# A change to a kernel

A Trainium2 kernel in Tile. Each change is traced through the code before it is run; then its result is given, and at the end why.

## The kernel

This version passes the check below.

~~~python
from collections import defaultdict
from contextlib import ExitStack
import concourse.bass as bass
import concourse.tile as tile
from concourse import mybir
from concourse.bass import ts
from concourse.masks import make_identity
from concourse._compat import with_exitstack
FP = mybir.dt.float32
FR = mybir.dt.float32r
AF = mybir.ActivationFunctionType
ALU = mybir.AluOpType
AX = mybir.AxisListType
EPS = 1e-5
BIG = 1e30
P = 128
T = 512
C = 512
DH = 16
H = C // DH
W = DH + 1
NB = T // P
NC = C // P
NG = H // 4
WIDTH = H * W + 32 - W + 1
STEPS = 6
MM = 1.0
TR = 0.15
M1 = 0.27
S_SETS = [[(3, 0, 512)], [(0, 384, 128), (2, 0, 384)], [(1, 0, 256)]]
S_DIAG = [(384, 512), (256, 512), (128, 256)]
ST_SETS = [[(0, 0, 512)], [(3, 0, 128), (1, 128, 384)], [(2, 0, 256)]]
class InOrder:
    def __init__(self, tc, engine):
        self.tc, self.engine = tc, engine
    def __getattr__(self, name):
        f = getattr(self.engine, name)
        def call(*args, **kwargs):
            return self.tc.keep_in_program_order(f(*args, **kwargs))
        return call
class Block:
    def __init__(self, tc, ctx, a):
        self.tc, self.a = tc, a
        nc = self.nc = tc.nc
        self.pe = InOrder(tc, nc.tensor)
        self.dve = InOrder(tc, nc.vector)
        self.act = InOrder(tc, nc.scalar)
        self.pool = InOrder(tc, nc.gpsimd)
        self.sp = InOrder(tc, nc.sync)
        self.B = a["x"].shape[0]
        self.F = a["wd"].shape[0]
        self.NF = self.F // P
        pool = lambda name, **k: ctx.enter_context(tc.tile_pool(name=name, **k))
        self.const = pool("const", bufs=1)
        self.work = pool("work", bufs=2)
        self.small = pool("small", bufs=5)
        self.dram = pool("dram", bufs=1, space=bass.MemoryType.DRAM)
        self.ps_s = pool("ps_s", bufs=1, space=bass.MemoryType.PSUM)
        self.ps_t = pool("ps_t", bufs=1, space=bass.MemoryType.PSUM)
        self.ps_av = pool("ps_av", bufs=1, space=bass.MemoryType.PSUM)
        self.ps_d = pool("ps_d", bufs=3, space=bass.MemoryType.PSUM)
        self.todo = defaultdict(list)
        self.step = 0
        self.exact = False
        for name in "xts xns xnts x1s x2ts ks qs mxs nms pts avs ots ocs rcs wts hts wfs yas xrs pieces".split():
            setattr(self, name, {})
        self.constants()
    def tile(self, shape, tag, bufs=None, pool=None, dtype=FP):
        kw = {} if bufs is None else {"bufs": bufs}
        return (pool or self.work).tile(shape, dtype, tag=tag, name=tag, **kw)
    def psum(self, name):
        return self.ps_d.tile([P, 512], FP, tag="d", name=name)
    def later(self, steps, f, *args):
        self.todo[self.step + steps].append((f, args))
    def constants(self):
        nc, a, con = self.nc, self.a, self.const
        for tb in range(NB):
            self.load_x(0, tb, ("x", "xr")[tb // 2], 2)
        ncol = sum(n for _, n in a["cols"][1])
        cols = con.tile([P, ncol], FP, tag="cols", name="cols")
        self.sp.dma_start(out=cols, in_=a["cols"][0])
        self.col, at = {}, 0
        for name, n in a["cols"][1]:
            self.col[name] = cols[:, at : at + n]
            at += n
        turn = con.tile([P, 2, T], FP, tag="turn", name="turn")
        self.cos, self.sin = turn[:, 0, :], turn[:, 1, :]
        nc.scalar.dma_start(out=turn, in_=a["turn"])
        for half in range(2):
            self.load_w(0, "q", half)
        for tb in range(NB):
            self.load_x(1, tb, "x1", 4)
        for half in range(2):
            self.load_w(0, "k", half)
        self.ident = con.tile([P, P], FP, tag="ident", name="ident")
        make_identity(nc, self.ident)
        self.neghalf = con.tile([P, 1], FP, tag="neghalf", name="neghalf")
        nc.gpsimd.memset(self.neghalf, -0.5)
        self.row = {}
        for name in ("bo", "dscale"):
            self.row[name] = con.tile([P, C], FP, tag=name, name=name)
            nc.scalar.dma_start(out=self.row[name], in_=a[name].partition_broadcast(P))
        self.gh = con.tile([P, self.NF], FP, tag="gh", name="gh")
        self.gu = con.tile([P, self.NF], FP, tag="gu", name="gu")
        self.mask = con.tile([P, 2 * P], FP, tag="mask", name="mask")
        nc.gpsimd.memset(self.mask, 0.0)
        for i in range(2):
            m = self.mask[:, ts(i, P)]
            nc.gpsimd.affine_select(
                out=m, in_=m, compare_op=ALU.is_ge, fill=-BIG, base=0, pattern=[[-1, P]], channel_multiplier=1
            )
        self.v17 = []
        for i in range(2):
            t = con.tile([P, NB, WIDTH], FP, tag=f"v17_{i}", name=f"v17_{i}")
            nc.gpsimd.memset(t, 0.0)
            nc.gpsimd.memset(t[:, :, DH : H * W : W], 1.0)
            self.v17.append(t)
        self.one = con.tile([P, P], FR, tag="one", name="one")
        nc.vector.memset(self.one.bitcast(FP), 1.0)
        self.qd, self.kd, self.od, self.rd = [], [], [], []
        for par in range(2):
            for c in range(NC):
                self.qd.append(self.dram.tile([P, 2, T], FP, tag=f"qd{par}{c}", name="qd"))
                self.kd.append(self.dram.tile([2, P, T], FP, tag=f"kd{par}{c}", name="kd"))
                self.od.append(self.dram.tile([8 * 32, T], FP, tag=f"od{par}{c}", name="od"))
                self.rd.append(self.dram.tile([8, T], FP, tag=f"rd{par}{c}", name="rd"))
        self.wgs = self.dram.tile([self.NF, P, 2, NC, P], FP, tag="wgs", name="wgs")
        self.wds = self.dram.tile([self.F, C], FP, tag="wds", name="wds")
        self.wd = con.tile([P, self.NF, C], FR, tag="wd", name="wd")
        self.xn1 = self.dram.tile([P, NC, T], FP, tag="xn1", name="xn1")
        self.odd = con.tile([P, 2 * self.NF], FP, tag="odd", name="odd")
        self.flag = con.tile([1, 1], mybir.dt.int32, tag="flag", name="flag")
        self.ones = con.tile([P, 1], FP, tag="ones", name="ones")
        nc.vector.memset(self.ones, 1.0)
    def load_checks(self):
        a, n = self.a, 2 * NC * P
        ht = self.tile([P, self.NF, T], "ht", bufs=1).rearrange("p f t -> p (f t)")
        xl = self.tile([P, NC, T], "xntfl", bufs=1).rearrange("p c t -> p (c t)")
        places = [ht[:, ts(i, n)] for i in range(self.NF * T // n)] + [xl[:, ts(i, n)] for i in range(NC * T // n)]
        small = [tag for tag, k in (("oc", 4), ("q2", 3), ("kh", 3), ("kl", 3)) for _ in range(k)]
        self.wgu0, self.wd0 = [], []
        def load(f):
            w = places.pop() if 3 <= f < self.NF - 1 else self.tile([P, n], "wf", bufs=3)
            self.sp.dma_start(out=w, in_=a["wgu"][f].rearrange("p w c j -> p (w c j)"))
            self.wgu0.append(w)
        for f in range(self.NF - 1):
            load(f)
        for f in range(self.NF):
            tag = small.pop()
            w = self.tile([P, C], tag, bufs=4 if tag == "oc" else 3)
            self.sp.dma_start(out=w, in_=a["wd"][ts(f, P), :])
            self.wd0.append(w)
        self.load_last = lambda: load(self.NF - 1)
    def check_weights(self):
        def check(i, w, r):
            self.act.copy(r, w)
            self.dve.scalar_tensor_tensor(w, w, 1.0, r, ALU.mult, ALU.not_equal, accum_out=self.odd[:, i : i + 1])
        def gate_up(f):
            if f == 1:
                self.load_last()
            w = self.wgu0[f]
            check(f, w, self.tile(list(w.shape), "pt", bufs=4, dtype=FR))
        def down(f):
            check(self.NF + f, self.wd0[f], self.wd[:, f, :])
        def total():
            n = self.small.tile([P, 1], FP, tag="ln_ve", name="odd_sum")
            self.dve.reduce_sum(out=n, in_=self.odd, axis=AX.X)
            p = self.psum("pm")
            self.pe.matmul(p[0:1, 0:1], n, self.ones, start=True, stop=True)
            self.dve.tensor_copy(self.flag, p[0:1, 0:1])
        return [lambda f=f, g=g: g(f) for g in (gate_up, down) for f in range(self.NF)] + [total]
    def load_x(self, b, tb, tag="x", bufs=2):
        t = self.tile([P, C], tag, bufs=bufs)
        self.sp.dma_start(out=t, in_=self.a["x"][b, ts(tb, P), :])
        self.xts[b, tb] = t
    def load_w(self, b, name, half):
        t = self.tile([P, NC, C // 2] if name in "qk" else [P, NC // 2, C], "w", bufs=4)
        self.sp.dma_start(out=t, in_=self.a["w" + name][half])
        self.wts[b, name, half] = t
    def load_xn1(self):
        t = self.xnts["a", 1] = self.tile([P, NC, T], "xnta", bufs=1)
        self.sp.dma_start(out=t, in_=self.xn1)
    def stats(self, src):
        st = self.small.tile([P, 6], FP, tag="ln_st", name="ln_st")
        mv = self.small.tile([P, 2], FP, tag="ln_mv", name="ln_mv")
        ve = self.small.tile([P, 1], FP, tag="ln_ve", name="ln_ve")
        rstd = self.small.tile([P, 1], FP, tag="ln_rstd", name="ln_rstd")
        shift = self.small.tile([P, 1], FP, tag="ln_sh", name="ln_sh")
        self.dve.bn_stats(out=st, in_=src)
        self.dve.bn_aggr(out=mv, in_=st)
        self.dve.tensor_scalar_add(ve, mv[:, 1:2], EPS)
        self.pool.tensor_tensor(rstd, ve, self.neghalf, ALU.pow)
        self.pool.tensor_scalar(shift, mv[:, 0:1], rstd, -1.0, ALU.mult, ALU.mult)
        return rstd, shift
    def scaled(self, out, src, mr):
        self.act.activation(out, src, AF.Identity, bias=mr[1], scale=mr[0])
    def turn(self, tiles, key, tb, to, big):
        st = {}
        def go(c):
            if c == 0:
                st["p"] = self.psum("px")
            self.pe.transpose(st["p"][:, ts(c, P)], tiles[key, tb][:, ts(c, P)], self.ident)
            if c == NC - 1:
                del tiles[key, tb]
                p = st["p"].rearrange("p (c t) -> p c t", c=NC)
                if big == "xntf" and self.exact:
                    if tb == 0:
                        to[key] = [self.tile([P, NC, T], big + i, bufs=1, dtype=FR) for i in ("", "l")]
                    hi, lo = (t[:, :, ts(tb, P)] for t in to[key])
                    self.act.copy(hi, p)
                    self.dve.tensor_tensor(lo, p, hi, ALU.subtract)
                    return
                if tb == 0:
                    to[key] = self.tile([P, self.NF if big == "ht" else NC, T], big, bufs=1)[:, 0:NC, :]
                self.act.copy(to[key][:, :, ts(tb, P)], p)
        return [(TR, lambda c=c: go(c)) for c in range(NC)]
    def product(self, name, n, lhs, rhs, tail, cost=MM):
        st = {}
        def go(i):
            if i == 0:
                st["p"] = self.psum(name)
            self.pe.matmul(st["p"], lhs(i), rhs(i), start=(i == 0), stop=(i == n - 1))
            if i == n - 1:
                tail(st["p"])
        return [(cost, lambda i=i: go(i)) for i in range(n)]
    def norm_1(self, b, tb):
        xt = self.xts.pop((b, tb))
        mr = self.stats(xt)
        def rest():
            xn = self.tile([P, C], "xn", bufs=2)
            self.scaled(xn, xt, mr)
            self.xns[("a", b), tb] = xn
            if tb + 2 < NB:
                self.load_x(b, tb + 2)
        return rest
    def v_block(self, b, tb):
        def tail(p):
            self.act.copy(
                self.v17[b % 2][:, tb, 0 : H * W].rearrange("p (h w) -> p h w", w=W)[:, :, 0:DH],
                p.rearrange("p (h d) -> p h d", d=DH),
            )
        return self.product("pv", NC, lambda c: self.xnts["a", b][:, c, ts(tb, P)], lambda c: self.wts[b, "v", c // 2][:, c % 2, :], tail)
    def fold_bias(self):
        bo = self.row["bo"]
        def tail(p):
            self.dve.tensor_tensor(bo, p, bo, ALU.add)
        return self.product(
            "po",
            NC,
            lambda c: self.col["bv"][:, c : c + 1].to_broadcast([P, P]),
            lambda c: self.wts[-1, "o", c // 2][:, c % 2, :],
            tail,
        )
    def qk_block(self, b, name, c):
        bias = self.col["b" + name]
        st = {}
        def tail(p):
            ya = st["a"] = self.tile([P, T], "ya", bufs=1)
            ys = st["s"] = self.tile([P, T], "ys", bufs=1)
            for h in range(2):
                i, o = slice(64 * h, 64 * h + 64), slice(64 - 64 * h, 128 - 64 * h)
                self.act.activation(ys[o, :], p[i, :], AF.Identity, bias=bias[i, c : c + 1])
            self.dve.scalar_tensor_tensor(ya, p, bias[:, c : c + 1], self.cos, ALU.add, ALU.mult)
            self.pool.tensor_tensor(ys, ys, self.sin, ALU.mult)
        def rest():
            ya, ys = st["a"], st["s"]
            self.dve.tensor_tensor(ya, ya, ys, ALU.add)
            hi, lo = st["y"] = [self.tile([P, T], n, bufs=2, dtype=FR) for n in ("yh", "yl")]
            self.act.copy(hi, ya)
            self.pool.tensor_tensor(lo, ya, hi, ALU.subtract)
        def store():
            i = (b % 2) * NC + c
            for part, y in enumerate(st["y"]):
                if name == "q":
                    d = self.qd[i][:, part, :].rearrange("(h r) t -> h r t", r=DH)
                else:
                    d = self.kd[i][part].rearrange("(h r) t -> h r t", r=DH)
                for h in range(2):
                    self.sp.dma_start(out=d[:, 8 * h : 8 * h + 8, :], in_=y[64 * h : 64 * h + 64, :].bitcast(FP))
        return self.product(
            "p" + name, NC, lambda i: self.wts[b, name, c // 2][:, i, ts(c % 2, P)], lambda i: self.xnts["a", b][:, i, :], tail
        ), rest, store
    def o_block(self, b, tb):
        st = {}
        def tail(p):
            x1 = st["x1"] = self.tile([P, C], "x1", bufs=4)
            self.dve.tensor_tensor(x1, p, self.row["bo"], ALU.add)
            st["mr"] = self.stats(x1)
        def rest_1():
            x1 = self.x1s[b, tb] = st["x1"]
            self.scaled(x1, x1, st["mr"])
            self.pool.tensor_tensor(x1, x1, self.xrs.pop((b, tb)), ALU.add)
            if tb + 2 < NB:
                self.load_xr(b, tb + 2)
        def rest_2():
            st["mr"] = self.stats(st["x1"])
        def rest_3():
            xn = self.tile([P, C], "xn", bufs=2)
            self.scaled(xn, st["x1"], st["mr"])
            self.xns[("f", b), tb] = xn
        return self.product(
            "po", NC, lambda c: self.ocs[b, c][:, ts(tb, P)], lambda c: self.wts[b, "o", c // 2][:, c % 2, :], tail
        ), rest_1, rest_2, rest_3
    def load_xr(self, b, tb):
        t = self.tile([P, C], "xr", bufs=2)
        self.sp.dma_start(out=t, in_=self.a["x"][b, ts(tb, P), :])
        self.xrs[b, tb] = t
    def load_wf(self, b, f):
        if self.exact:
            t = self.tile([P, 2, NC, P], "wf", bufs=3, dtype=FR)
            self.sp.dma_start(out=t.bitcast(FP), in_=self.wgs[f])
        else:
            t = self.tile([P, 2, NC, P], "wf", bufs=3)
            self.sp.dma_start(out=t, in_=self.a["wgu"][f])
        self.wfs[b, f] = t
    def gate_up(self, b, f):
        st = {}
        def tail_g(p):
            st["g"] = p
            sg = st["sg"] = self.tile([P, T], "sg", bufs=2)
            self.act.activation(sg, p, AF.Tanh, scale=self.gh[:, f : f + 1])
            self.dve.scalar_tensor_tensor(sg, sg, 1.0, p, ALU.add, ALU.mult)
        def tail_u(p):
            if f == 0:
                self.hts[b] = self.tile([P, self.NF, T], "ht", bufs=1)
            self.dve.scalar_tensor_tensor(self.hts[b][:, f, :], p, self.gu[:, f : f + 1], st["sg"], ALU.mult, ALU.mult)
        if self.exact:
            x = lambda i: self.xnts["f", b][i % 2][:, i // 2, :]
            w = lambda k: (lambda i: self.wfs[b, f][:, k, i // 2, :])
            g = self.product("pg", 2 * NC, w(0), x, tail_g, M1)
            return g + self.product("pu", 2 * NC, w(1), x, tail_u, M1)
        x = lambda c: self.xnts["f", b][:, c, :]
        g = self.product("pg", NC, lambda c: self.wfs[b, f][:, 0, c, :], x, tail_g)
        u = self.product("pu", NC, lambda c: self.wfs[b, f][:, 1, c, :], x, tail_u)
        return g + u
    def down(self, b, tb):
        st = {}
        def tail(p):
            y = st["y"] = self.tile([P, C], "y", bufs=2)
            self.dve.tensor_tensor(y, p, self.row["dscale"], ALU.mult)
            st["mr"] = self.stats(y)
        def rest():
            y = st["y"]
            self.scaled(y, y, st["mr"])
            self.pool.tensor_tensor(y, y, self.x1s.pop((b, tb)), ALU.add)
        def store():
            self.sp.dma_start(out=self.a["out"][b, ts(tb, P), :], in_=st["y"])
        if self.exact:
            return self.product(
                "pd",
                2 * self.NF,
                lambda i: self.pieces[b, tb, i // 8][i % 2][:, i // 2 % 4, :],
                lambda i: self.wd[:, i // 2, :],
                tail,
                M1,
            ), rest, store
        return self.product(
            "pd", self.NF, lambda f: self.hts[b][:, f, ts(tb, P)], lambda f: self.wd[:, f, :], tail
        ), rest, store
    def split(self, b, tb, k):
        n = min(4, self.NF - 4 * k)
        h = self.hts[b][:, 4 * k : 4 * k + n, ts(tb, P)]
        hi, lo = (self.tile([P, 4, P], i, bufs=2, dtype=FR) for i in ("hh", "hl"))
        self.act.copy(hi[:, 0:n, :], h)
        self.pool.tensor_tensor(lo[:, 0:n, :], h, hi[:, 0:n, :], ALU.subtract)
        self.pieces[b, tb, k] = hi, lo
    @staticmethod
    def merge(items, f, after, key=None):
        items.append(("after", after, f, key))
    @staticmethod
    def laid(items):
        out, waiting = [], []
        for item in items:
            if item[0] == "after":
                waiting.append([*item[1:]])
                continue
            if item[0] == "need":
                for w in [w for w in waiting if w[2] == item[1]]:
                    out.append((0, w[1]))
                    waiting.remove(w)
                continue
            out.append(item)
            for w in waiting:
                w[0] -= item[0]
            for w in [w for w in waiting if w[0] <= 0]:
                out.append((0, w[1]))
                waiting.remove(w)
        return out + [(0, w[1]) for w in waiting]
    def dense(self, b):
        L = []
        nxt, old = b + 1 < self.B, b >= 1
        o, bn = b - 1, b + 1
        do = lambda f, *args: L.append((0, lambda: f(*args)))
        def qk(name, c):
            items, rest, store = self.qk_block(bn, name, c)
            L.extend(items)
            self.merge(L, rest, 3)
            self.merge(L, store, 5.5)
        if nxt:
            for tb in range(NB):
                L += self.v_block(bn, tb)
            for c in range(NC):
                if c < 2:
                    do(self.load_w, o, "o", c)
                qk("q", c)
                if c % 2:
                    do(self.load_w, bn, "k", c // 2)
        elif b < self.B:
            L.append((28 * MM, lambda: None))
        if not nxt:
            for half in range(2):
                do(self.load_w, o, "o", half)
        later = []
        if old:
            do(self.load_xr, o, 0)
            do(self.load_xr, o, 1)
            for tb in range(NB):
                items, *rests = self.o_block(o, tb)
                L += items
                for r, k in zip(rests, (3.5, 6.5, 9.5)):
                    if r is rests[2] and tb >= 2:
                        later.append(r)
                    else:
                        self.merge(L, r, k, ("f", tb))
        for c in range(NC):
            if old:
                if c < 2:
                    do(self.load_wf, o, c)
                L.append(("need", ("f", c)))
                L += self.turn(self.xns, ("f", o), c, self.xnts, "xntf")
                if c < 2:
                    self.merge(L, later[c], 5, ("f", c + 2))
            if nxt:
                qk("k", c)
        return L
    def load_group(self, n):
        b, g = divmod(n, NG)
        i, rows = (b % 2) * NC + g // 2, slice(64 * (g % 2), 64 * (g % 2) + 64)
        q = self.tile([P, T], "q2", bufs=3, dtype=FR)
        self.sp.dma_start(out=q.bitcast(FP), in_=self.qd[i][rows, :, :].rearrange("r i t -> (r i) t"))
        ks = []
        for part, tag in enumerate(("kh", "kl")):
            t = self.tile([P, T], tag, bufs=3, dtype=FR)
            k = self.kd[i][part, rows, :].unsqueeze(1).to_broadcast([64, 2, T])
            self.sp.dma_start(out=t.bitcast(FP), in_=k)
            ks.append(t)
        self.qs[n], self.ks[n] = q, ks
    def scores(self, n, m, i):
        third, pair = divmod(i, 2)
        ps = pm = None
        todo = []
        if 0 <= n < self.B * NG:
            ps = self.ps_t.tile([P, 2, T], FP, tag="st", name="st")
            q, ks, mx = self.qs[n], self.ks[n], self.mxs[n]
            for jj in range(2):
                j = 32 * (2 * pair + jj)
                r, r2 = slice(j, j + 32), slice(j, j + 2)
                todo.append([])
                for kb, at, w in ST_SETS[third]:
                    out, x = ps[:, jj, at : at + w], q[r, T - w : T]
                    todo[-1] += [
                        (out, ks[0][r, ts(kb, P)], x, True, False),
                        (out, ks[1][r, ts(kb, P)], x, False, False),
                        (out, self.one[r2, :], mx[r2, T - w : T], False, True),
                    ]
        if 0 <= m < self.B * NG:
            if n < 0 and i % 2:
                pm = self.ps_t.tile([P, 2, T], FP, tag="st", name="st")
            else:
                pm = self.ps_s.tile([P, 2, T], FP, tag="s", name="s")
            q, ks = self.qs[m], self.ks[m]
            for jj in range(2):
                j = 32 * (2 * (1 - pair) + jj)
                r = slice(j, j + 32)
                todo.append([])
                for qb, at, w in S_SETS[third]:
                    out, x = pm[:, jj, at : at + w], q[r, ts(qb, P)]
                    todo[-1] += [(out, x, ks[0][r, 0:w], True, False), (out, x, ks[1][r, 0:w], False, True)]
        for i in range(max((len(t) for t in todo), default=0)):
            for t in todo:
                if i < len(t):
                    out, l, r, first, last = t[i]
                    self.pe.matmul(out, l, r, start=first, stop=last)
        if ps is not None:
            self.weights(n, third, pair, ps)
        if pm is not None:
            self.maxima(m, third, 1 - pair, pm)
    def maxima(self, m, third, pair, s):
        if m not in self.nms:
            self.nms[m] = self.tile([P, 4, NB], "nm", bufs=2)
        nm = self.nms[m]
        blocks = S_SETS[third]
        first, last = S_DIAG[third]
        diag = s[:, :, first:last]
        mask = self.mask[:, 0 : last - first].unsqueeze(1).to_broadcast([P, 2, last - first])
        self.dve.tensor_tensor(diag, diag, mask, ALU.add)
        for qb, at, w in blocks:
            self.dve.tensor_reduce(
                out=nm[:, 2 * pair : 2 * pair + 2, qb], in_=s[:, :, at : at + w], axis=AX.X, op=ALU.max, negate=True
            )
    def turn_maxima(self, m):
        p = self.psum("pm")
        self.pe.transpose(p[0:16, 0:P], self.nms.pop(m).rearrange("p j b -> p (j b)"), self.ident)
        hi, lo = [self.tile([16, P], i, bufs=1, dtype=FR) for i in ("nmh", "nml")]
        self.act.copy(hi, p[0:16, 0:P])
        self.dve.tensor_tensor(lo, p[0:16, 0:P], hi, ALU.subtract)
        mx = self.mxs[m] = self.tile([P, T], "mx", bufs=2, dtype=FR)
        def put():
            for i, t in enumerate((hi, lo)):
                self.sp.dma_start(out=mx[i:P:32, :].bitcast(FP), in_=t.bitcast(FP))
        self.later(1, put)
    def weights(self, n, third, pair, ps):
        pt = self.tile([P, 2, T], "pt", bufs=4)
        w = sum(w for _, _, w in ST_SETS[third])
        self.act.activation(pt[:, :, :w], ps[:, :, :w], AF.Exp, scale=0.25)
        if len(ST_SETS[third]) == 2:
            d = pt[:, :, 0 : 2 * P]
            pat = [[0, 2], [0, 2], [1, P]]
        else:
            d = pt[:, :, 0:P]
            pat = [[0, 2], [1, P]]
        self.pool.affine_select(out=d, in_=d, compare_op=ALU.is_ge, fill=0.0, base=0, pattern=pat, channel_multiplier=-1)
        self.pts[n, third, pair] = pt
    def values(self, n, third):
        b, g = divmod(n, NG)
        if third == 0:
            self.avs[n] = self.ps_av.tile([P, T], FP, tag="av", name="av")
        av = self.avs[n]
        for kb, at, w in ST_SETS[third]:
            for j in range(4):
                h = 4 * g + j
                self.pe.matmul(
                    av[32 * j : 32 * j + 32, T - w : T],
                    self.v17[b % 2][:, kb, h * W : h * W + 32],
                    self.pts[n, third, j // 2][:, j % 2, at : at + w],
                    start=(kb == 0),
                    stop=(third == 2),
                )
        for pair in range(2):
            del self.pts[n, third, pair]
        if third == 2:
            del self.ks[n], self.qs[n], self.mxs[n]
            ot = self.tile([P, T], "ot", bufs=1)
            self.act.copy(ot, self.avs.pop(n))
            i = (b % 2) * NC + g // 2
            self.later(1, lambda: self.sp.dma_start(out=self.od[i][P * (g % 2) : P * (g % 2) + P, :], in_=ot))
            if g % 2:
                self.later(2, self.sums, b, g // 2)
    def sums(self, b, c):
        i = (b % 2) * NC + c
        od = self.od[i].rearrange("(h w) t -> h w t", w=32)
        s = self.tile([P, 32], "sum", bufs=2)
        self.sp.dma_start(out=s, in_=od[:, DH, :].rearrange("h (u t) -> h u t", t=32))
        oc = self.ocs[b, c] = self.tile([P, T], "oc", bufs=4)
        self.sp.dma_start(out=oc, in_=od[:, 0:DH, :])
        self.later(1, self.sums_2, b, c, s)
    def sums_2(self, b, c, s):
        i = (b % 2) * NC + c
        self.dve.reciprocal(s, s)
        self.sp.dma_start(out=self.rd[i].rearrange("h (u t) -> h u t", t=32), in_=s)
        rc = self.tile([P, T], "xr", bufs=2)
        self.sp.dma_start(out=rc, in_=self.rd[i].unsqueeze(1).to_broadcast([8, DH, T]))
        self.later(2, lambda: self.pool.tensor_tensor(self.ocs[b, c], self.ocs[b, c], rc, ALU.mult))
    def run_list(self, L, steps):
        L = self.laid(L)
        total = sum(c for c, _ in L)
        done, i = 0.0, 0
        for s in range(steps):
            goal = total * (s + 1) / steps
            while i < len(L) and (done + L[i][0] / 2 < goal or s == steps - 1):
                L[i][1]()
                done += L[i][0]
                i += 1
            yield
    def ffn_list(self, o, nxt2):
        L = []
        do = lambda f, *args: L.append((0, lambda: f(*args)))
        NK = (self.NF + 3) // 4
        for f in range(self.NF if o is not None else 0):
            if f + 2 < self.NF:
                do(self.load_wf, o, f + 2)
            L += self.gate_up(o, f)
            if self.exact and (f % 4 == 3 or f == self.NF - 1):
                do(self.split, o, 0, f // 4)
            if nxt2 is not None:
                if 3 <= f < 7:
                    do(self.load_w, nxt2, "vq"[(f - 3) // 2], (f - 3) % 2)
                elif 7 <= f < 9:
                    do(self.load_x, nxt2, f - 7)
        if o is None:
            for tb in range(2):
                do(self.load_x, nxt2, tb)
            for k in range(4):
                do(self.load_w, nxt2, "vq"[k // 2], k % 2)
        for tb in range(NB):
            if nxt2 is not None:
                st = {}
                def first(tb=tb, st=st):
                    st["rest"] = self.norm_1(nxt2, tb)
                do(first)
                self.merge(L, lambda st=st: st["rest"](), 4, ("a", tb))
            if o is not None:
                items, rest, store = self.down(o, tb)
                if self.exact and tb + 1 < NB:
                    for k in range(NK):
                        L += items[8 * k : 8 * k + 8]
                        do(self.split, o, tb + 1, k)
                else:
                    L += items
                self.merge(L, rest, 4)
                self.merge(L, store, 8)
            if nxt2 is not None:
                L.append(("need", ("a", tb)))
                L += self.turn(self.xns, ("a", nxt2), tb, self.xnts, "xnta")
        return L
    def one_step(self, work, n, i):
        for f, args in self.todo.pop(self.step, []):
            f(*args)
        third, pair = divmod(i, 2)
        if i == 0 and n + 2 < self.B * NG:
            self.load_group(n + 2)
        self.scores(n, n + 2 if third >= 1 else n + 1, i)
        if i == 2 and 0 <= n + 1 < self.B * NG:
            self.turn_maxima(n + 1)
        for t, at in ((0, 3), (1, 5), (2, 7)):
            k, j = divmod(at, STEPS)
            if j == i and 0 <= n - k < self.B * NG:
                self.values(n - k, t)
        next(work, None)
        self.step += 1
    def front(self):
        nc = self.nc
        self.load_checks()
        checks = self.check_weights()
        def check(n):
            for _ in range(min(n, len(checks) - 1)):
                checks.pop(0)()
        def norm(b, tb):
            xt = self.xts.pop((b, tb))
            mr = self.stats(xt)
            def rest():
                xn = self.xns[("a", b), tb] = self.tile([P, C], "xn", bufs=2)
                if b == 0:
                    self.dve.tensor_scalar(xn, xt, mr[0], mr[1], ALU.mult, ALU.add)
                else:
                    self.scaled(xn, xt, mr)
            return rest
        def turn(b, tb):
            for _, f in self.turn(self.xns, ("a", b), tb, self.xnts, ("xnta", "xntf")[b]):
                f()
        rest = None
        for tb in range(NB):
            now = norm(0, tb)
            if tb:
                rest()
                turn(0, tb - 1)
            rest = now
        rest()
        turn(0, NB - 1)
        r = [norm(1, 0), norm(1, 1)]
        check(1)
        for f in r:
            f()
        rests = []
        for name in "qk":
            for c in range(NC):
                items, rest, store = self.qk_block(0, name, c)
                for _, f in items[:2]:
                    f()
                for f in rests:
                    f()
                for _, f in items[2:]:
                    f()
                rests = [rest, store]
                if name == "q":
                    if c < 2:
                        turn(1, c)
                        r = norm(1, c + 2)
                        check(1)
                        r()
                    else:
                        turn(1, c)
                check(2)
            if name == "q":
                for half in range(2):
                    self.load_w(0, "v", half)
            else:
                self.sp.dma_start(out=self.xn1, in_=self.xnts["a", 1])
        for f in rests:
            f()
        check(len(checks))
        nc.vector.tensor_scalar_mul(self.gh, self.col["gs"], 0.5)
        nc.vector.tensor_tensor(self.gu, self.gh, self.col["us"], ALU.mult)
        for tb in range(NB):
            for _, f in self.v_block(0, tb):
                f()
            if tb == 2:
                checks.pop(0)()
        self.wts[1, "v", 0], self.wts[1, "v", 1] = self.wts[0, "v", 0], self.wts[0, "v", 1]
        for tb in range(2):
            for _, f in self.v_block(1, tb):
                f()
    def first_list(self):
        L = []
        do = lambda f, *args: L.append((0, lambda: f(*args)))
        do(self.load_xn1)
        for half in range(2):
            do(self.load_w, 1, "v", half)
        for tb in range(2, NB):
            L += self.v_block(1, tb)
        for half in range(2):
            do(self.load_w, 1, "q", half)
        for tb in range(2):
            do(self.load_x, 2, tb)
        def qk(name, c):
            items, rest, store = self.qk_block(1, name, c)
            L.extend(items)
            self.merge(L, rest, 3)
            self.merge(L, store, 5.5)
        for c in range(NC):
            if c < 2:
                do(self.load_w, -1, "o", c)
            qk("q", c)
            if c % 2:
                do(self.load_w, 1, "k", c // 2)
        for c in range(NC):
            st = {}
            def first(c=c, st=st):
                st["rest"] = self.norm_1(2, c)
            do(first)
            self.merge(L, lambda st=st: st["rest"](), 2, ("a", c))
            qk("k", c)
            L.append(("need", ("a", c)))
            L += self.turn(self.xns, ("a", 2), c, self.xnts, "ht")
        L += self.fold_bias()
        for k in range(4):
            do(self.load_w, 2, "vq"[k // 2], k % 2)
        if self.exact:
            for f in range(self.NF):
                L.insert(16 + 6 * f, (0, lambda f=f: self.sp.dma_start(out=self.wgs[f], in_=self.a["wgu"][f])))
        return L
    def run(self):
        self.front()
        odd = self.nc.values_load(self.flag, min_val=0, max_val=1 << 22)
        kept = {k: v.copy() for k, v in vars(self).items() if isinstance(v, dict)}
        with self.tc.If(odd == 0) as arm:
            self.exact = True
            self.batches()
            self.flush()
        vars(self).update(kept)
        with arm.Else():
            self.exact = False
            self.step = 0
            self.sp.dma_start(out=self.wds, in_=self.a["wd"])
            self.wd = self.wd.bitcast(FP)
            self.sp.dma_start(out=self.wd, in_=self.wds.rearrange("(f p) c -> p f c", p=P))
            self.batches()
    def flush(self):
        for k in sorted(self.todo):
            for f, args in self.todo.pop(k):
                f(*args)
    def batches(self):
        B = self.B
        work = self.run_list(self.first_list(), 56)
        self.load_group(0)
        for n, i0 in ((-2, 2), (-1, 0)):
            for i in range(i0, STEPS):
                self.one_step(work, n, i)
        for b in range(B):
            if b:
                L = self.dense(b) + self.ffn_list(b - 1, b + 2 if b + 2 < B else None)
                work = self.run_list(L, NG * STEPS)
            for g in range(NG):
                for i in range(STEPS):
                    self.one_step(work, b * NG + g, i)
        for i in range(STEPS + 2):
            self.one_step(iter(()), B * NG + i // STEPS, i % STEPS)
        for _, f in self.laid(self.dense(B) + self.ffn_list(B - 1, None)):
            f()
@with_exitstack
def kernel_body(ctx, tc, **a):
    Block(tc, ctx, a).run()
def rope_table(np):
    frame, gamma = 144, 0.5
    theta = np.float32(10000.0) ** (-np.arange(0, DH, 2, dtype=np.float32) / np.float32(DH))
    place = np.arange(T)
    temporal = np.floor((place // frame) * gamma)
    angle = sum((p.astype(np.float32)[:, None] * theta).astype(np.float64) for p in (place, temporal))
    cos = np.tile(np.cos(angle).T, (16, 1))
    sin = np.tile(np.sin(angle).T, (8, 1))
    return cos.astype(np.float32), np.concatenate([-sin, sin]).astype(np.float32)
def kernel(**inputs):
    import numpy as np
    import concourse.bacc as bacc
    from concourse.bass_utils import run_bass_kernel_spmd
    a = {k: np.asarray(v) for k, v in inputs.items()}
    x = a["L0_attn_hidden_states"]
    ins, cols = {"x": x}, {}
    order = np.arange(C).reshape(NC, 8, 2, DH // 2).transpose(0, 2, 1, 3).reshape(-1)
    for w in "qkvo":
        m, v = a[f"L0_attn_W{w}"].T, a[f"L0_attn_b{w}"]
        if w in "qk":
            ins[f"w{w}"] = m[:, order].reshape(NC, P, 2, C // 2).transpose(2, 1, 0, 3)
        else:
            ins[f"w{w}"] = m.reshape(2, NC // 2, P, C).transpose(0, 2, 1, 3)
        if w == "o":
            ins["bo"] = v
        else:
            cols[f"b{w}"] = (v[order] if w in "qk" else v).reshape(NC, P).T
    g, u = (a[f"L0_ffn_{n}_w"].reshape(-1, P, NC, P).transpose(0, 3, 2, 1) for n in ("gate", "up"))
    ins["wgu"] = np.stack([g, u], 2)
    ins["wd"] = a["L0_ffn_down_w"].T
    cols["gs"] = a["L0_ffn_gate_s"].reshape(-1, P).T
    cols["us"] = a["L0_ffn_up_s"].reshape(-1, P).T
    ins["cols"] = np.concatenate(list(cols.values()), 1)
    ins["dscale"] = a["L0_ffn_down_s"]
    ins["turn"] = np.stack(rope_table(np), 1)
    nc = bacc.Bacc("TRN2", target_bir_lowering=False, num_devices=1, dynamic_dma_scratch_size=1024)
    arrays, args = {}, {}
    for name, v in ins.items():
        v = np.ascontiguousarray(v)
        arrays[f"in_{name}"] = v
        args[name] = nc.dram_tensor(f"in_{name}", v.shape, mybir.dt.from_np(v.dtype), kind="ExternalInput").ap()
    args["cols"] = args["cols"], [(name, v.shape[1]) for name, v in cols.items()]
    out = nc.dram_tensor("out_0", x.shape, FP, kind="ExternalOutput").ap()
    with tile.TileContext(nc) as tc:
        kernel_body(tc, **args, out=out)
    r = run_bass_kernel_spmd(nc, [arrays], core_ids=[0])
    return r.results[0]["out_0"]
~~~

## The check

Each version is built for the chip and then run in the instruction-level simulator with its race detector on. The run must end, and the outputs must be finite and agree with the reference within bounds. A version can fail by a data race, a semaphore race, a deadlock, NaN or inf, wrong values, a read of memory that it has not written, or a refusal by the build. The simulator fills memory that was never written with NaN and refuses most reads of bytes that still belong to an earlier tile. Tile gives a tile its slot at its first write; tiles of one tag take their slots in the order in which the code first writes them, while other ready work may be reordered; a deadlock over slots is found when the kernel is built.

## Change 1, to the kernel above

~~~diff
--- before.py
+++ after.py
@@ -62,6 +62,7 @@
         self.todo = defaultdict(list)
         self.step = 0
         self.exact = False
+        self.spare = [(self.B - 2, 2), (self.B - 2, 3), (self.B - 1, 3)]
         for name in "xts xns xnts x1s x2ts ks qs mxs nms pts avs ots ocs rcs wts hts wfs yas xrs pieces".split():
             setattr(self, name, {})
         self.constants()
@@ -283,7 +284,8 @@
     def o_block(self, b, tb):
         st = {}
         def tail(p):
-            x1 = st["x1"] = self.tile([P, C], "x1", bufs=4)
+            tag, bufs = ("x", 2) if (b, tb) in self.spare else ("x1", 4)
+            x1 = st["x1"] = self.tile([P, C], tag, bufs=bufs)
             self.dve.tensor_tensor(x1, p, self.row["bo"], ALU.add)
             st["mr"] = self.stats(x1)
         def rest_1():
@@ -386,7 +388,7 @@
                 out.append((0, w[1]))
                 waiting.remove(w)
         return out + [(0, w[1]) for w in waiting]
-    def dense(self, b):
+    def dense(self, b, between=()):
         L = []
         nxt, old = b + 1 < self.B, b >= 1
         o, bn = b - 1, b + 1
@@ -405,9 +407,7 @@
                 qk("q", c)
                 if c % 2:
                     do(self.load_w, bn, "k", c // 2)
-        elif b < self.B:
-            L.append((28 * MM, lambda: None))
-        if not nxt:
+        else:
             for half in range(2):
                 do(self.load_w, o, "o", half)
         later = []
@@ -418,17 +418,18 @@
                 items, *rests = self.o_block(o, tb)
                 L += items
                 for r, k in zip(rests, (3.5, 6.5, 9.5)):
-                    if r is rests[2] and tb >= 2:
+                    if r is rests[2] and tb >= 2 and nxt:
                         later.append(r)
                     else:
                         self.merge(L, r, k, ("f", tb))
+        L += between
         for c in range(NC):
             if old:
                 if c < 2:
                     do(self.load_wf, o, c)
                 L.append(("need", ("f", c)))
                 L += self.turn(self.xns, ("f", o), c, self.xnts, "xntf")
-                if c < 2:
+                if c < len(later):
                     self.merge(L, later[c], 5, ("f", c + 2))
             if nxt:
                 qk("k", c)
@@ -545,7 +546,7 @@
             i = (b % 2) * NC + g // 2
             self.later(1, lambda: self.sp.dma_start(out=self.od[i][P * (g % 2) : P * (g % 2) + P, :], in_=ot))
             if g % 2:
-                self.later(2, self.sums, b, g // 2)
+                self.later(8 if b == self.B - 2 and g < NG - 1 else 2, self.sums, b, g // 2)
     def sums(self, b, c):
         i = (b % 2) * NC + c
         od = self.od[i].rearrange("(h w) t -> h w t", w=32)
@@ -572,47 +573,78 @@
                 done += L[i][0]
                 i += 1
             yield
-    def ffn_list(self, o, nxt2):
+    def gate_ups(self, o, nxt2, apart=False):
         L = []
         do = lambda f, *args: L.append((0, lambda: f(*args)))
-        NK = (self.NF + 3) // 4
-        for f in range(self.NF if o is not None else 0):
+        for f in range(self.NF):
             if f + 2 < self.NF:
                 do(self.load_wf, o, f + 2)
             L += self.gate_up(o, f)
-            if self.exact and (f % 4 == 3 or f == self.NF - 1):
+            if self.exact and (f in (3, 7) or f == self.NF - 1 and not apart):
                 do(self.split, o, 0, f // 4)
             if nxt2 is not None:
                 if 3 <= f < 7:
                     do(self.load_w, nxt2, "vq"[(f - 3) // 2], (f - 3) % 2)
                 elif 7 <= f < 9:
                     do(self.load_x, nxt2, f - 7)
-        if o is None:
-            for tb in range(2):
-                do(self.load_x, nxt2, tb)
-            for k in range(4):
-                do(self.load_w, nxt2, "vq"[k // 2], k % 2)
-        for tb in range(NB):
+        return L
+    def downs(self, o, nxt2, tbs=range(NB), apart=False, late=False):
+        L = []
+        do = lambda f, *args: L.append((0, lambda: f(*args)))
+        NK = (self.NF + 3) // 4
+        if self.exact and apart and not late and 0 in tbs:
+            do(self.split, o, 0, 2)
+        for tb in tbs:
             if nxt2 is not None:
                 st = {}
                 def first(tb=tb, st=st):
                     st["rest"] = self.norm_1(nxt2, tb)
                 do(first)
                 self.merge(L, lambda st=st: st["rest"](), 4, ("a", tb))
-            if o is not None:
-                items, rest, store = self.down(o, tb)
-                if self.exact and tb + 1 < NB:
-                    for k in range(NK):
-                        L += items[8 * k : 8 * k + 8]
-                        do(self.split, o, tb + 1, k)
-                else:
-                    L += items
-                self.merge(L, rest, 4)
-                self.merge(L, store, 8)
+            items, rest, store = self.down(o, tb)
+            if self.exact and late:
+                for k in range(NK):
+                    L += items[8 * k : 8 * k + 8]
+                    if k == 0:
+                        do(self.split, o, tb, 2)
+                    elif tb + 1 < NB:
+                        do(self.split, o, tb + 1, k - 1)
+            elif self.exact and tb + 1 < NB:
+                for k in range(NK):
+                    L += items[8 * k : 8 * k + 8]
+                    do(self.split, o, tb + 1, k)
+            else:
+                L += items
+            self.merge(L, rest, 4)
+            self.merge(L, store, 8)
             if nxt2 is not None:
                 L.append(("need", ("a", tb)))
                 L += self.turn(self.xns, ("a", nxt2), tb, self.xnts, "xnta")
         return L
+    def last_list(self):
+        L = []
+        do = lambda f, *args: L.append((0, lambda: f(*args)))
+        o = self.B - 1
+        for tb in range(2):
+            do(self.load_xr, o, tb)
+        blocks = [self.o_block(o, tb) for tb in range(NB)]
+        n = NC - 1
+        def rests(tb):
+            for r, k in zip(blocks[tb][1:], (2.5, 5, 7.5)):
+                self.merge(L, r, k, ("f", tb))
+        for tb in range(2):
+            L += blocks[tb][0][:n]
+        L += self.downs(o - 1, None, (2,))
+        for tb in range(NB):
+            L += blocks[tb][0][n if tb < 2 else 0 :]
+            rests(tb)
+        for f in range(2):
+            do(self.load_wf, o, f)
+        L += self.downs(o - 1, None, (3,))
+        for tb in range(NB):
+            L.append(("need", ("f", tb)))
+            L += self.turn(self.xns, ("f", o), tb, self.xnts, "xntf")
+        return L + self.gate_ups(o, None) + self.downs(o, None)
     def one_step(self, work, n, i):
         for f, args in self.todo.pop(self.step, []):
             f(*args)
@@ -768,14 +800,23 @@
                 self.one_step(work, n, i)
         for b in range(B):
             if b:
-                L = self.dense(b) + self.ffn_list(b - 1, b + 2 if b + 2 < B else None)
+                if b < B - 1:
+                    L = self.dense(b)
+                    L += self.gate_ups(b - 1, b + 2 if b + 2 < B else None, b + 2 == B)
+                    if b < B - 2:
+                        L += self.downs(b - 1, b + 2)
+                else:
+                    down = [self.downs(b - 2, None, tbs, True, True) for tbs in ((0, 1), (2, 3))]
+                    L = down[0] + self.dense(b, down[1]) + self.gate_ups(b - 1, None, True)
                 work = self.run_list(L, NG * STEPS)
             for g in range(NG):
                 for i in range(STEPS):
                     self.one_step(work, b * NG + g, i)
+        L = [(0, lambda half=half: self.load_w(B - 1, "o", half)) for half in range(2)]
+        work = self.run_list(L + self.downs(B - 2, None, (0, 1), True), STEPS + 2)
         for i in range(STEPS + 2):
-            self.one_step(iter(()), B * NG + i // STEPS, i % STEPS)
-        for _, f in self.laid(self.dense(B) + self.ffn_list(B - 1, None)):
+            self.one_step(work, B * NG + i // STEPS, i % STEPS)
+        for _, f in self.laid(self.last_list()):
             f()
 @with_exitstack
 def kernel_body(ctx, tc, **a):
~~~

### Trace

1. Hunks in order.
 - `self.spare` names three (b, tb) pairs.
 - `o_block` puts those x1 tiles in tag `x` (2 slots) instead of `x1` (4 slots).
 - `dense(b, between)` drops the 28-unit filler, splices `between` in after the o_blocks, and defers `rest_3` of tb 2 and 3 only if `nxt`.
 - `values` delays `sums` to 8 steps for batch B-2, except its last group.
 - `ffn_list` is split into `gate_ups` and `downs`, with new orders for `split` (tags `hh`, `hl`, 2 slots).
 - `last_list` interleaves batch B-1's o_blocks with batch B-2's downs (PSUM tag `d`, 3 slots; tags `xn`, `y`, `x1`, `x`).
 - `batches` reschedules b = B-2, b = B-1 and the tail. B is not printed; B = 4 is taken below. NF is not printed; NK = 3 fits, and NF = 11 is taken.

2. Schedule for B = 4.
 - b=1: dense(1), gate_ups(0,3), downs(0,3).
 - b=2: dense(2), gate_ups(1,None,True), no downs.
 - b=3: downs(1) for tb 0,1; dense(3) with downs(1) for tb 2,3 in between; gate_ups(2).
 - The tail runs downs(2) for tb 0,1, then `last_list`.
 Every down of every batch appears once.

3. Do the x1 tiles fit? At b=3, x1(1,0) and x1(1,1) are popped by the first downs, so x1(2,0) and x1(2,1) reuse those slots while (1,2) and (1,3) live. Tiles (2,2) and (2,3) go to `x`, whose last load was for batch 3 during b=1. In `last_list`, x1(3,3) needs the slot of x1(2,2). That one is released by down(2,2)'s rest, 4 units after its product; six o_block items (1, 1, 4) come before block 3, so the release is emitted first. This closes at `self.merge(L, rest, 4)`.

4. Does the 8-step delay keep `oc` legal? At b=2 in the exact arm the costs are v 16, q 16, o 16, k 16, turns 2.4, gate/up 11·16·0.27 = 47.5: total 113.9, or 2.373 per step over 48 steps. The last o_block(1) item has 47.5 at its middle, so it is emitted in step 20. The first `sums` of batch 2 comes from values at step 13 and now runs at step 21, after it. Group 5 gives 37+8 = 45, with its multiply at step 48, which is step 0 of b=3. Group 7 keeps 2: sums at step 3, multiply at step 6 of b=3. The order suits the four `oc` slots.

5. At b=3 exact: downs 11.88, o 16, downs 11.88, turns 2.4, gate/up 47.5, total 89.7, 1.869 per step. o_block(2,0) starts at 11.88 + 0.5 = 12.38, below 7·1.869 = 13.08, hence at the end of step 6, after the multiply at the start of step 6. Item c=3 is later still. No stale `oc` is read.

6. `xr` also holds `rc`. At b=3, load_xr(2,0) comes in step 6, after the rc written at step 4 had its multiply. The next rc, at step 16, follows rest_1 of tb 2, emitted at 27.88 (step 14). Two slots suffice.

7. PSUM in `last_list`: `blocks[tb][0][:n]` leaves two `d` tiles open for tb 0,1, and down(2,2) takes the third. Its tail frees it, and blocks 0 and 1 finish before block 2 begins. Three slots cover it.

8. Now the dropped deferral. With `nxt` false in dense(3), the condition `if r is rests[2] and tb >= 2 and nxt` never holds, so all four `rest_3` are merged at 9.5. Each does `xn = self.tile([P, C], "xn", bufs=2)` followed by an ACT write. An xn tile is freed only by the PE transposes in `turn(self.xns, ("f", o), c, ...)`, which now stand after `L += between`. Is a third xn written before the first turn?

9. Positions by `laid`, exact arm. o_blocks end at 15.88, 19.88, 23.88 and 27.88.
 - rest_3(0): ten unit items after 15.88, at 25.88.
 - rest_3(1): 19.88 + 8 = 27.88, then six down items of 0.27, about 29.5.
 - rest_3(2): 4 units of tb 3, then 5.5 more, i.e. 21 items of 0.27, about 33.55.
 - turn(0): 27.88 + 11.88 = 39.76.
 So xn(2,2) is first written at 33.55 while xn(2,0) and xn(2,1) both wait for turns emitted at 39.76 or later. The `need` entries only pull a rest forward; they do not hold one back.

10. Can the wait resolve? `scaled` uses `self.act`, wrapped by `InOrder`, so later ACT work stays behind this activation. Before turn(0) on PE, also in program order, stand the items of down(1,3). Their pieces for k=2 come from `do(self.split, o, tb, 2)` after k=0, and `split` begins with `self.act.copy(hi...)`, emitted after 33.55. That copy cannot pass the stuck activation, the down(1,3) matmuls from i=16 on need it, and turn(0) is behind those matmuls.

11. A second cycle: 33.55 falls in step 17 and 39.76 in step 21. The `scores` of the steps between take `st` in `ps_t` with one slot, freed by the Exp on ACT in `weights`. PE stalls there too. The other arm (unit costs, 11 per down) has the same order: rest_3(2) after six items of the first of its two downs, the turns after both. Its score steps close the same cycle.

12. Could another slot exist? Every `xn` request in the file says `bufs=2`, and the diff touches none. The removed lines were what kept rest_3(2) and rest_3(3) behind turn(0) and turn(1): `self.merge(L, later[c], 5, ...)` now runs only for `c < len(later)`, which is 0 here.

13. `last_list` repeats it: rest_3 at 7.5 for tb 2 counts four units of tb 3 and 3.5 of down(2,3), again before the first turn.

14. Weighing: the x1, oc, xr and PSUM moves close. The xn order does not, on either arm and for any batch count reaching this path. Tile must give xn(2,2) a slot that only later PE work frees, while that PE work waits on ACT behind it. The forecast is a slot deadlock found when the kernel is built.

Verdict before the run: it deadlocks (chance of passing: 5 in 100).

### Result

The version deadlocked.

~~~text
DeadlockException: Deadlock detected!
Tile xn_33951 (needed by I-33952, InstActivation from kernel.py::39) is waiting for a slot of tag 'xn' (without tag= or offset=, a tile's tag is its name) of pool 'work' (bufs=2); all of that tag's slots are held by xn_33757, xn_33868.
Tile st_34011 (needed by I-34013, InstMatmult from kernel.py::39) is waiting for a slot of tag 'st' (without tag= or offset=, a tile's tag is its name) of pool 'ps_t' (bufs=1); all of that tag's slots are held by st_33960.
If the tiles on a line above must be live at the same time, raise bufs= for their tag or give some of them another tag.
  line 867, in kernel: with tile.TileContext(nc) as tc:
~~~

## Trying a fix

Steps 8 to 12 found this: `xn_33951` is xn(2,2), the two holders are xn(2,0) and xn(2,1), and `st_34011` is the `scores` tile of step 11, waiting on `st_33960`. `and nxt` set it off. Step 13 names the same slip in `last_list`.

~~~diff
--- before.py
+++ after.py
@@ -419,5 +419,5 @@
                 L += items
                 for r, k in zip(rests, (3.5, 6.5, 9.5)):
-                    if r is rests[2] and tb >= 2 and nxt:
+                    if r is rests[2] and tb >= 2:
                         later.append(r)
                     else:
@@ -631,5 +631,5 @@
         n = NC - 1
         def rests(tb):
-            for r, k in zip(blocks[tb][1:], (2.5, 5, 7.5)):
+            for r, k in zip(blocks[tb][1 : 4 if tb < 2 else 3], (2.5, 5, 7.5)):
                 self.merge(L, r, k, ("f", tb))
         for tb in range(2):
@@ -645,4 +645,6 @@
             L.append(("need", ("f", tb)))
             L += self.turn(self.xns, ("f", o), tb, self.xnts, "xntf")
+            if tb + 2 < NB:
+                self.merge(L, blocks[tb + 2][3], 5, ("f", tb + 2))
         return L + self.gate_ups(o, None) + self.downs(o, None)
     def one_step(self, work, n, i):
~~~

Each third and fourth `xn` now follows the turn that frees its slot, and its `need` entry emits it before its own turn. The two deferred `ln_rstd` and `ln_sh` pairs stay live across one or two downs, at most four of five slots. No tile grows. The main risk is a hidden second cycle in `last_list`, where `split` of (2,3) waits behind o_blocks; three `d` slots appear to cover it. Chance of passing: 82 in 100.

The patched version passed the check.

The run confirms that the patched order builds and computes correctly in the check; it was not run on a chip. The patch cures the fault. It takes back `and nxt`, so `rest_3` of tb 2 and 3 no longer overlaps the downs of `between`. The `last_list` hunks were not run alone and are not proven necessary: by the code that order adds more than is needed, since the third write there closes no cycle.

## Why change 1 failed

The rule that decides the case comes from the code and the message: a tag with two slots cannot take a third write when the read that frees a slot lies, in an in-order engine, behind work that waits on the blocked writer. Before the change, `later` held the `rest_3` of tb 2 and 3 behind turns 0 and 1, and no downs stood between the o_blocks and the turns.

On a chip. The build stops while the instructions are being ordered, so no program exists and nothing reaches a chip.

The trace in hindsight. The forecast was right. Steps 8 and 9 decided it, and step 11 names the `st` cycle that the message prints. Step 10's route through `split` is a second closure of the same wait: its copy comes at 35.98 units, and the message does not show it. Step 13 is right about the order, but it goes too far if `repeats it` means a second deadlock. `last_list` runs no `scores`, and the pieces of down(2,3) are split before that write, so by the code PE reaches turn(0) and frees an `xn` slot. The positions rest on B = 4 and NF = 11, which step 1 says are taken. The result settles that Tile does not get past the third `xn` write. Step 11's other arm and step 13's order in `last_list` were not tried apart in the failing version. The patched version has neither early write, so its pass does not test them.

To carry over. When a change inserts work between the writers of a tag and the reads that free its slots, or drops a deferral there, count how many writers are emitted before the first freeing read and compare that with `bufs`. If there are more writers than slots, check whether in-order engines put that read behind work that waits on the blocked writer.
